# A change to a kernel

A Trainium2 kernel in raw Bass. Each change is traced through the code before it is run; then its result is given, and at the end why.

## The inputs

From the reference program:

~~~python
kernel_name = 'mk_macaron_d1_jaxref_r8_9aa959'
~~~

The reference program's inputs, by name, type and shape:

~~~text
L0_attn_x: float32 [8, 512, 128]
L0_attn_w_q: float32 [128, 128]
L0_attn_w_k: float32 [128, 32]
L0_attn_w_v: float32 [128, 32]
L0_attn_w_o: float32 [128, 128]
L0_ffn_ln1_w: float32 [128]
L0_ffn_ln1_b: float32 [128]
L0_ffn_w_qkv: float32 [128, 384]
L0_ffn_w_proj: float32 [128, 128]
L0_ffn_ln2_w: float32 [128]
L0_ffn_ln2_b: float32 [128]
L0_ffn_gate_w: float32 [128, 8]
L0_ffn_gate_b: float32 [8]
L0_ffn_w1: float32 [8, 128, 512]
L0_ffn_w2: float32 [8, 512, 128]
~~~

## The kernel

This version passes the check below. Parts that the changes do not touch are left out, as marked.

~~~python
from collections import namedtuple
from contextlib import ExitStack
import numpy as np
import concourse.bass as bass
from concourse import mybir
F32 = mybir.dt.float32
F32R = mybir.dt.float32r
U32 = mybir.dt.uint32
ALU = mybir.AluOpType
ACT = mybir.ActivationFunctionType
AX = mybir.AxisListType
P = 128
B, S, D = 8, 512, 128
H, HD = 16, 8
QT = S // P
NT = B * QT
G, J = 4, 4
NG = B * G
KV = 4
E, HID = 8, 512
HT = HID // P
V1 = HD + 1
NBLK = NT + E
# ... lines 24 to 39 stand in the diff
    pass
def sems(ctx, nc, tag, names):
    handles, fields, values = [], [], []
    for entry in names.split():
        name, _, n = entry.partition(":")
        new = [nc.alloc_semaphore(name=f"{tag}_{name}{i}") for i in range(int(n or 1))]
# ... lines 46 to 53 left out
def layer_norm(dve, c, s, value, src, dst, var_ready, std_ready, count):
    nc = c.nc
    dve.sem_inc(s.held, 1)
    for t in range(QT):
        ins = nc.vector.bn_stats(c.stats[:, t, :], src(t))
    ins.then_inc(s.ln, 1)
    dve.wait_ge(s.ln, value + 1)
    dve.sem_inc(s.held, 1)
    for t in range(QT):
        ins = nc.vector.bn_aggr(c.moments[:, t, :], c.stats[:, t, :])
    ins.then_inc(s.ln, 1)
    dve.wait_ge(s.ln, value + 2)
    nc.vector.tensor_scalar(c.vareps[:, :], c.moments[:, :, 1], EPS, None, ALU.add).then_inc(var_ready, 1)
# ... lines 67 to 69 left out
    for t in range(QT):
        ins = nc.vector.tensor_scalar(dst(t), src(t), c.moments[:, t, 0:1], c.rstd[:, t:t + 1],
                                      ALU.subtract, ALU.mult)
    ins.then_inc(s.ln, 1)
# ... lines 74 to 76 left out
    c.nc.scalar.activation(c.std[:, :], c.vareps[:, :], ACT.Sqrt).then_inc(std_ready, 1)
def setup(nc, c, a):
    with ExitStack() as ctx:
        s = sems(ctx, nc, "set", "weights x zeroed swapped spread")
        block = ctx.enter_context(nc.Block())
# ... lines 82 to 96 stand in the diff
                (c.w2[:, :].rearrange("p (g n) -> p g n", g=E * HT), a["w2"].rearrange("e (k p) n -> p (e k) n", p=P)),
            ]
            c.late_loads = len(late) + NBLK // 8
            for b in range(B):
                sp.dma_start(cols(c.X, b * S, S).rearrange("p (t d) -> p t d", t=QT),
                             a["x"][b].rearrange("(t p) d -> p t d", p=P)).then_inc(s.x, 16)
            for dst, src in loads:
                sp.dma_start(dst, src).then_inc(s.weights, 16)
            for dst, src in late:
                sp.dma_start(dst, src).then_inc(c.late, 16)
            sp.wait_ge(s.zeroed, 1)
            for k in range(NBLK // 8):
                sp.dma_start(c.sorted_x[k * 8 * P:(k + 1) * 8 * P, :].rearrange("(p r) d -> p (r d)", p=P),
                             c.N[:, 0:8 * D]).then_inc(c.late, 16)
            sp.wait_ge(s.x, 16 * B)
        @block.gpsimd
        def _(pool):
# ... lines 114 to 117 left out
            nc.gpsimd.affine_select(out=c.ident[:, :], in_=c.ident[:, :], compare_op=ALU.not_equal, fill=1.0,
                                    base=0, pattern=[[-1, P]], channel_multiplier=1)
            nc.gpsimd.affine_select(out=c.upper[:, :], in_=c.upper[:, :], compare_op=ALU.is_gt, fill=0.0,
                                    base=0, pattern=[[1, P]], channel_multiplier=-1)
            nc.gpsimd.iota(c.blocks_i[:, :], pattern=[[1, NBLK]], base=0, channel_multiplier=0)
            nc.gpsimd.iota(c.thresh_i[:, :], pattern=[[P, NT]], base=0, channel_multiplier=0)
            nc.gpsimd.iota(c.down_i[:, :], pattern=[[-1, E]], base=E, channel_multiplier=0).then_inc(s.spread, 1)
        @block.vector
        def _(dve):
# ... lines 127 to 133 stand in the diff
            dve.wait_ge(s.spread, 2)
# ... lines 135 to 147 stand in the diff
            c.N[:, t * D:(t + 1) * D], None,
            c.sorted_y[:, :], bass.IndirectOffsetOnAxis(ap=c.pos[:, t:t + 1], axis=0)).then_inc(gathered, 16)
def combine(dve, c, s, b, gathered, count):
    dve.wait_ge(gathered, count)
    n, y, x = (cols(v, b * S, S) for v in (c.N, c.Y, c.X))
    c.nc.vector.tensor_tensor(n, n, y, ALU.add).then_inc(s.summed, 1)
    dve.wait_ge(s.summed, b + 1)
# ... lines 155 to 165 stand in the diff
        hi = [w[:, 1024:1536], w[:, 1536:2048]]
        lo = [w[:, 2048:2560], w[:, 2560:3072]]
# ... lines 168 to 181 stand in the diff
                for b in range(B):
                    gather_outputs(pool, c, b, s.gathered)
                    pool.wait_ge(s.gathered, 16 * QT * (b + 1))
            if stage == 0:
# ... lines 186 to 192 stand in the diff
                if gather:
                    combine(dve, c, s, b, s.gathered, 16 * QT * (b + 1))
                    dve.wait_ge(s.combined, b + 1)
                if ffn:
                    layer_norm(dve, c, s, b * 8, lambda t: cols(c.X, b * S + t * D, D),
                               lambda t: cols(c.Y, b * S + t * D, D), s.var, s.std, 2 * b)
                    wait(dve, s.transposed, b)
                    layer_norm(dve, c, s, b * 8 + 4, lambda t: cols(c.Y, b * S + t * D, D),
                               lambda t: n_sb[:, t * D:(t + 1) * D], s.var, s.std, 2 * b + 1)
                else:
                    wait(dve, s.transposed, b)
                    layer_norm(dve, c, s, b * 4, lambda t: cols(c.X, b * S + t * D, D),
                               lambda t: n_sb[:, t * D:(t + 1) * D], s.var, s.std, b)
# ... lines 206 to 241 stand in the diff
                    nc.scalar.activation(zT, T[:, :], ACT.Identity, bias=c.ln[:, 1:2],
# ... lines 243 to 277 stand in the diff
                pe.wait_ge(s.ln, b * 4 * norms + 4 * norms)
                wait(pe, s.zT, b)
                for t in range(QT):
                    ins = nc.tensor.transpose(T[:, t * P:(t + 1) * P], n_sb[:, t * D:(t + 1) * D], c.ident[:, :])
                ins.then_inc(s.transposed, 1)
                pe.wait_ge(s.zT, b + 1)
# ... lines 284 to 314 stand in the diff
    BANKS = 3
# ... lines 316 to 408 stand in the diff
            def next_bank():
# ... lines 410 to 437 stand in the diff
                bank = next_bank()
                pe.wait_ge(s.out_copied, n + 1)
                for t in range(QT):
                    ins = nc.tensor.transpose(bank[:, t * P:(t + 1) * P], c.outT[:, t * P:(t + 1) * P], c.ident[:, :])
# ... lines 442 to 577 stand in the diff
        block = ctx.enter_context(nc.Block())
        w = c.work
        a_sb, aT, n_sb, uT = w[:, 0:512], w[:, 512:1024], w[:, 1024:1536], w[:, 1536:2048]
        T, pp, T2, lp = c.bank[0], c.bank[1], c.bank[2], c.bank[3]
        weight = c.wproj if ffn else c.wo
        res = c.Y if ffn else c.X
        def ahead(eng, body):
# ... lines 585 to 589 left out
        def _(pool):
            def stage_in(b):
                wait(pool, s.turned, b)
                nc.gpsimd.tensor_copy(a_sb, cols(c.N, b * S, S)).then_inc(s.staged, 1)
            stage_in(0)
            stage_in(1)
            with pool.Fori(1, B - 1) as b:
                stage_in(b + 1)
        @block.tensor
        def _(pe):
            def project_out(b):
                pe.wait_ge(s.staged, b + 1)
                wait(pe, s.aT, b)
                for t in range(QT):
                    ins = nc.tensor.transpose(T[:, t * P:(t + 1) * P], a_sb[:, t * P:(t + 1) * P], c.ident[:, :])
                ins.then_inc(s.turned, 1)
                pe.wait_ge(s.aT, b + 1)
                wait(pe, s.added, b)
                for t in range(QT):
                    ins = nc.tensor.matmul(pp[:, t * P:(t + 1) * P], aT[:, t * P:(t + 1) * P], weight[:, :],
                                           start=True, stop=True)
                ins.then_inc(s.proj, 1)
            def gate(b):
                pe.wait_ge(s.ln, 4 * b + 4)
                wait(pe, s.uT, b)
                for t in range(QT):
                    ins = nc.tensor.transpose(T2[:, t * P:(t + 1) * P], n_sb[:, t * P:(t + 1) * P], c.ident[:, :])
                ins.then_inc(s.nT, 1)
                pe.wait_ge(s.uT, b + 1)
                wait(pe, s.logged, b)
# ... lines 620 to 622 left out
                ins.then_inc(s.logit, 1)
            def body(b, more):
                if more:
                    project_out(b + 1)
                if ffn:
                    gate(b)
# ... lines 629 to 636 left out
            def body(b, more):
                if more:
                    copy_in(b + 1)
                if ffn:
                    square_root(act, c, s.var, s.std, b)
                    act.wait_ge(s.nT, b + 1)
                    wait(act, s.logit, b)
                    nc.scalar.activation(uT, T2[:, :], ACT.Identity, bias=c.ln[:, 3:4],
                                         scale=c.ln[:, 2:3]).then_inc(s.uT, 1)
                    nc.scalar.activation(cols(c.N, b * S, S), n_sb, ACT.Copy).then_inc(s.kept, 1)
# ... lines 647 to 678 left out
        block = ctx.enter_context(nc.Block())
# ... lines 680 to 686 left out
        nblk, ends, base = small[:, 64:72], small[:, 72:80], small[:, 80:88]
# ... lines 688 to 733 left out
        def _(pe):
            pe.wait_ge(s.onehot, 1)
            nc.tensor.matmul(rank_ps[:, 0:TE], c.upper[:, :], onehot, start=True, stop=True).then_inc(s.counted, 1)
            nc.tensor.matmul(tot_ps[:, 0:TE], c.ones[:, :], onehot, start=True, stop=True).then_inc(s.counted, 1)
        @block.gpsimd
        def _(pool):
            pool.wait_ge(s.positions, 1)
            for t in range(NT):
                nc.gpsimd.indirect_dma_start(
                    c.sorted_x[:, :], bass.IndirectOffsetOnAxis(ap=c.pos[:, t:t + 1], axis=0),
                    c.N[:, t * D:(t + 1) * D], None).then_inc(s.scattered, 16)
            pool.wait_ge(s.scattered, 16 * NT)
def experts(nc, c, stage):
    with ExitStack() as ctx:
        s = sems(ctx, nc, f"e{stage}", "loaded:4 turned uT hidden gelu hidden_turned hT out out_copied stored:4")
        block = ctx.enter_context(nc.Block())
        w = c.work
        ring = 4
        turns = NBLK // ring
# ... lines 753 to 770 left out
        def _(sp):
            def load(i, r, k):
                wait(sp, s.turned, i - ring + 1)
                sp.dma_start(x_sb[r], c.sorted_x[bass.ds(i * P, P), :]).then_inc(s.loaded[r], 16)
            def step(i, r, k):
                if exists(i + 3):
                    load(i + 3, (r + 3) % ring, k)
            for i in range(3):
                load(i, i, 0)
            blocks(sp, step)
        @block.gpsimd
        def _(pool):
            def step(i, r, k):
                pool.wait_ge(s.out_copied, i + 1)
                pool.dma_start(c.sorted_y[bass.ds(i * P, P), :], y_sb[r]).then_inc(s.stored[r], 16)
            blocks(pool, step)
            for r in range(ring):
                pool.wait_ge(s.stored[r], 16 * NBLK // ring)
        @block.tensor
        def _(pe):
            def turn(i, r, k):
                pe.wait_ge(s.loaded[r], 16 * (k + 1))
                wait(pe, s.uT, i - 1)
                nc.tensor.transpose(Tp[r % 2][:, 0:P], x_sb[r], c.ident[:, :]).then_inc(s.turned, 1)
# ... lines 795 to 831 left out
        def _(act):
# ... lines 833 to 837 left out
            def gelu(i, par):
                act.wait_ge(s.hidden, i + 1)
                wait(act, s.hidden_turned, i - 1)
                nc.scalar.activation(h_sb[par], hp[par][:, :], ACT.Gelu_apprx_tanh).then_inc(s.gelu, 1)
            def step(i, r, k):
                if exists(i + 2):
                    affine(i + 2, r % 2)
                if exists(i + 1):
                    gelu(i + 1, (r + 1) % 2)
# ... lines 847 to 851 left out
        def _(dve):
            def step(i, r, k):
                dve.wait_ge(s.hidden_turned, i + 1)
                wait(dve, s.out, i - 1)
                nc.vector.tensor_copy(hT[r % 2], hTp[r % 2][:, :]).then_inc(s.hT, 1)
                dve.wait_ge(s.out, i + 1)
                wait(dve, s.stored[r], 16 * k)
                nc.vector.tensor_copy(y_sb[r], yp[r % 2][:, 0:D]).then_inc(s.out_copied, 1)
            blocks(dve, step)
def finish(nc, c, out):
    with ExitStack() as ctx:
        s = sems(ctx, nc, "fin", "gathered:8 summed combined stored")
        block = ctx.enter_context(nc.Block())
        @block.gpsimd
        def _(pool):
            for b in range(B):
                gather_outputs(pool, c, b, s.gathered[b])
        @block.vector
        def _(dve):
            for b in range(B):
                combine(dve, c, s, b, s.gathered[b], 16 * QT)
        @block.sync
        def _(sp):
            for b in range(B):
                sp.wait_ge(s.combined, b + 1)
                sp.dma_start(out[b].rearrange("(t p) d -> p t d", p=P),
                             cols(c.X, b * S, S).rearrange("p (t d) -> p t d", t=QT)).then_inc(s.stored, 16)
            sp.wait_ge(s.stored, 16 * B)
def build(nc, a, out):
    with ExitStack() as ctx:
        def sb(name, shape, dt=F32):
            return ctx.enter_context(nc.sbuf_tensor(name, shape, dt))
        c = Core()
        c.nc = nc
# ... lines 886 to 900 stand in the diff
        c.maxima = sb("maxima", [P, 32])
        c.maxT = sb("maxT", [16, 4 * P], F32R)
        c.zero_rows = sb("zero_rows", [2, SLOT])
        c.recip = sb("recip", [P, QT * J])
        c.logits, c.reset = sb("logits", [P, NT * E]), sb("reset", [P, E * NT])
# ... lines 906 to 916 stand in the diff
        for stage, ffn in enumerate((True, False, True)):
            project(nc, c, stage, ffn, gather=stage == 1)
            attend(nc, c, stage, ffn)
            finish_attention(nc, c, stage, ffn)
# ... lines 921 to 923 left out
        finish(nc, c, out)
def rope_tables():
    half = HD // 2
    inv = (np.float32(1.0) / np.float32(10000.0) ** (np.arange(half, dtype=np.float32) * np.float32(2.0) / np.float32(HD)))
# ... lines 928 to 944 stand in the diff
        arrays[f"in_{k}"] = v
        args[k] = nc.dram_tensor(f"in_{k}", v.shape, mybir.dt.from_np(v.dtype), kind="ExternalInput").ap()
    out = nc.dram_tensor("out_x", (B, S, D), F32, kind="ExternalOutput").ap()
    build(nc, args, out)
    r = run_bass_kernel_spmd(nc, [arrays], core_ids=[0])
    return r.results[0]["out_x"]
~~~

## The check

Each version is built for the chip and then run in the instruction-level simulator with its race detector on. The run must end, and the outputs must be finite and agree with the reference within bounds. A version can fail by a data race, a semaphore race, a deadlock, NaN or inf, wrong values, a read of memory that it has not written, or a refusal by the build. The simulator fills memory that was never written with NaN and refuses most reads of bytes that still belong to an earlier tile. The race detector takes semaphore waits and drains, with what follows from them, as order. Queue order serves between TensorE's matmuls and transposes, except in the row-tile case below; on another engine it does not order a compute instruction's write after an earlier compute instruction's read, whatever the distance. It also counts as data races, when nothing orders them, two engines on one PSUM bank and 32-partition quadrant, reads included; two matmuls from different row tiles of one tiling mode into one bank and quadrant; and two Pool instructions in which different Q7 cores both read or both write the same 16 partitions, the cores being counted from each operand's start partition. A wait on an engine's compute instruction covers its earlier compute instructions. Most reads of SBUF or PSUM bytes last written under another tensor's name are refused, padding included.

## Change 1, to the kernel above

~~~diff
--- before.py
+++ after.py
@@ -24,16 +24,19 @@
 EPS = 1e-5
 SCALE = float(1.0 / np.sqrt(HD))
 MROW = 32
-SLOT = J * S
+PAIRS = J // 2
+SLOT = PAIRS * S
+TILE = 64
+ROWS = 4 * HD
+VCOLS = G * QT * J * V1
+STORES = 16 * 4
 def wait(eng, sem, value):
     if isinstance(value, int) and value <= 0:
         return
     eng.wait_ge(sem, value)
 def batches(eng, body):
-    body(0)
-    with eng.Fori(1, B - 1) as b:
+    for b in range(B):
         body(b)
-    body(B - 1)
 def cols(tile, start, n):
     return tile[:, bass.ds(start, n)]
 class Core:
@@ -82,15 +85,16 @@
         @block.sync
         def _(sp):
             loads = [
-                (c.wqkv[:, :], a["w_qkv"]),
+                (c.wqk[:, :], a["w_qk"]), (c.wv_ffn[:, :], a["w_v_ffn"]),
                 (c.ln[:, 0:1], a["ln1_w"].rearrange("(p o) -> p o", o=1)),
                 (c.ln[:, 1:2], a["ln1_b"].rearrange("(p o) -> p o", o=1)),
                 (c.ln[:, 2:3], a["ln2_w"].rearrange("(p o) -> p o", o=1)),
                 (c.ln[:, 3:4], a["ln2_b"].rearrange("(p o) -> p o", o=1)),
-                (c.wq[:, :], a["w_q"]), (c.wk[:, :], a["w_k"]),
             ]
             late = [
-                (c.wproj[:, :], a["w_proj"]), (c.wv[:, :], a["w_v"]), (c.wo[:, :], a["w_o"]),
+                (c.wproj[:, :], a["w_proj"]),
+                (c.wqk_mid[:, :], a["w_qk_mid"]), (c.wqk_rot[:, :], a["w_qk_rot"]),
+                (c.wv[:, :], a["w_v"]), (c.wo[:, :], a["w_o"]),
                 (c.gate_w[:, :], a["gate_w"]), (c.cos[:, :], a["cos"]), (c.sin[:, :], a["sin"]),
                 (c.gate_b[:, :], a["gate_b"].rearrange("(o e) -> o e", o=1).broadcast_to((P, E))),
                 (c.w1[:, :].rearrange("p (e n) -> p e n", e=E), a["w1"].rearrange("e p n -> p e n")),
@@ -127,7 +131,7 @@
             nc.vector.memset(c.N[:, 0:8 * D], 0.0).then_inc(s.zeroed, 1)
             nc.vector.memset(c.zero_rows[:, :], 0.0)
             nc.vector.memset(c.reset[:, :], 1.0).then_inc(s.swapped, 1)
-            nc.vector.memset(c.vstage[:, :], 1.0)
+            nc.vector.memset(c.V[:, :], 1.0)
             nc.vector.memset(c.bank[7], 0.0)
             dve.wait_ge(s.swapped, 1)
             nc.vector.memset(c.reset[:, :].rearrange("p (e t) -> p e t", e=E)[:, :, 0:1], 0.0)
@@ -135,13 +139,7 @@
             nc.vector.tensor_copy(c.blocks[:, :], c.blocks_i[:, :])
             nc.vector.tensor_copy(c.thresh[:, :], c.thresh_i[:, :])
             nc.vector.tensor_copy(c.down[:, :], c.down_i[:, :])
-            dve.wait_ge(s.weights, 16 * 7)
-            for w, sw in ((c.wq, c.wq_sw), (c.wk, c.wk_sw)):
-                wv = w[:, :].rearrange("p (h t c) -> p h t c", t=2, c=HD // 2)
-                sv = sw[:, :].rearrange("p (h t c) -> p h t c", t=2, c=HD // 2)
-                for t in range(2):
-                    ins = nc.vector.tensor_copy(sv[:, :, t, :], wv[:, :, 1 - t, :])
-            ins.then_inc(s.swapped, 1)
+            dve.wait_ge(s.weights, 16 * 6)
 def gather_outputs(pool, c, b, gathered):
     for t in range(QT * b, QT * (b + 1)):
         pool.indirect_dma_start(
@@ -155,11 +153,10 @@
     c.nc.vector.scalar_tensor_tensor(out=x, in0=n, scalar=0.5, in1=x, op0=ALU.mult, op1=ALU.add)\
         .then_inc(s.combined, 1)
 def project(nc, c, stage, ffn, gather):
-    rows_k = P if ffn else KV * HD
     norms = 2 if ffn else 1
     with ExitStack() as ctx:
         s = sems(ctx, nc, f"p{stage}", "ln held var std transposed zT qk_ready v_ready "
-                 "hi lo v_staged stored:2 rot v_stored gathered summed combined rings")
+                 "hi lo v_staged stored:2 rot gathered summed combined rings")
         block = ctx.enter_context(nc.Block())
         w = c.work
         n_sb, zT = w[:, 0:512], w[:, 512:1024]
@@ -168,14 +165,13 @@
         rot = [w[:, 3072:3584], w[:, 3584:4096]]
         rot2 = [w[:, 4096:4608], w[:, 4608:5120]]
         T, qkp, vp, swp = c.bank[0], [c.bank[1], c.bank[2]], c.bank[3], [c.bank[4], c.bank[5]]
-        rows = [P, rows_k]
         if ffn:
-            wts = [c.wqkv[:, 0:D], c.wqkv[:, D:2 * D]]
-            wv = c.wqkv[:, 2 * D:3 * D]
+            wts = [c.wqk[:, 0:D], c.wqk[:, D:2 * D]]
+            wv, nv = c.wv_ffn[:, :], D
         else:
-            wts = [c.wq[:, :], c.wk[:, :]]
-            wv = c.wv[:, :]
-        wsw = [c.wq_sw[:, :], c.wk_sw[:, :]]
+            wts = [c.wqk_mid[:, 0:D], c.wqk_mid[:, D:2 * D]]
+            wv, nv = c.wv[:, :], KV * HD
+        wsw = [c.wqk_rot[:, 0:D], c.wqk_rot[:, D:2 * D]]
         @block.gpsimd
         def _(pool):
             if gather:
@@ -186,7 +182,9 @@
                 nc.gpsimd.memset(c.Q[:, :].bitcast(F32), 0.0)
                 nc.gpsimd.memset(c.K[:, :].bitcast(F32), 0.0).then_inc(s.rings, 1)
                 pool.wait_ge(s.rings, 1)
-                nc.gpsimd.memset(c.K[MROW:MROW + 2, :].bitcast(F32), -1.0)
+                for tile in range(2):
+                    r = TILE * tile + ROWS
+                    nc.gpsimd.memset(c.K[r:r + 2, :].bitcast(F32), -1.0)
         @block.vector
         def _(dve):
             def norm(b):
@@ -206,36 +204,29 @@
             def low_parts(b):
                 if not ffn:
                     for i in range(2):
-                        r = rows[i]
                         dve.wait_ge(s.qk_ready, 2 * b + i + 1)
                         wait(dve, s.lo, 2 * b)
-                        nc.vector.tensor_tensor(rot[i][0:r, :], qkp[i][0:r, :], c.cos[0:r, :], ALU.mult)
-                        nc.vector.tensor_tensor(rot2[i][0:r, :], swp[i][0:r, :], c.sin[0:r, :], ALU.mult).then_inc(s.rot, 1)
+                        nc.vector.tensor_tensor(rot[i], qkp[i], c.cos[:, :], ALU.mult)
+                        nc.vector.tensor_tensor(rot2[i], swp[i], c.sin[:, :], ALU.mult).then_inc(s.rot, 1)
                     for i in range(2):
-                        r = rows[i]
                         dve.wait_ge(s.rot, 4 * b + i + 1)
-                        nc.vector.tensor_tensor(rot[i][0:r, :], rot[i][0:r, :], rot2[i][0:r, :], ALU.add).then_inc(s.rot, 1)
+                        nc.vector.tensor_tensor(rot[i], rot[i], rot2[i], ALU.add).then_inc(s.rot, 1)
                 for i in range(2):
-                    r = rows[i]
                     dve.wait_ge(s.hi, 2 * b + i + 1)
-                    wait(dve, s.stored[i], 16 * 2 * b)
+                    wait(dve, s.stored[i], STORES * b)
                     full = qkp[i] if ffn else rot[i]
-                    nc.vector.tensor_tensor(lo[i][0:r, :].bitcast(F32R), full[0:r, :], hi[i][0:r, :],
-                                            ALU.subtract).then_inc(s.lo, 1)
+                    nc.vector.tensor_tensor(lo[i].bitcast(F32R), full, hi[i], ALU.subtract).then_inc(s.lo, 1)
             norm(0)
-            for b in (0,):
-                norm(b + 1)
+            for b in range(B):
+                if b + 1 < B:
+                    norm(b + 1)
                 low_parts(b)
-            with dve.Fori(1, B - 1) as b:
-                norm(b + 1)
-                low_parts(b)
-            low_parts(B - 1)
         @block.scalar
         def _(act):
             def roots(b):
                 for k in range(norms):
                     square_root(act, c, s.var, s.std, norms * b + k)
-            def evacuate(b, last=False):
+            def evacuate(b):
                 act.wait_ge(s.transposed, b + 1)
                 wait(act, s.v_ready, b)
                 if ffn:
@@ -243,35 +234,29 @@
                                          scale=c.ln[:, 0:1]).then_inc(s.zT, 1)
                 else:
                     nc.scalar.activation(zT, T[:, :], ACT.Copy).then_inc(s.zT, 1)
-                if not last:
+                if b + 1 < B:
                     roots(b + 1)
                 for i in range(2):
-                    r = rows[i]
-                    wait(act, s.stored[i], 16 * 2 * b)
+                    wait(act, s.stored[i], STORES * b)
                     if ffn:
                         act.wait_ge(s.qk_ready, 2 * b + i + 1)
                         full = qkp[i]
                     else:
                         act.wait_ge(s.rot, 4 * b + i + 3)
                         full = rot[i]
-                    nc.scalar.activation(hi[i][0:r, :].bitcast(F32R), full[0:r, :], ACT.Copy).then_inc(s.hi, 1)
+                    nc.scalar.activation(hi[i].bitcast(F32R), full, ACT.Copy).then_inc(s.hi, 1)
                 act.wait_ge(s.v_ready, b + 1)
-                wait(act, s.stored[0], 16 * 2 * b)
-                wait(act, s.v_staged, b * QT)
-                wait(act, s.v_stored, 16 * b)
-                vs = c.vstage[:, :].rearrange("p (g k j e) -> p g k j e", g=G, k=QT, j=J)
+                vs = cols(c.V, b * VCOLS, VCOLS).rearrange("p (g k j e) -> p g k j e", g=G, k=QT, j=J)
                 for t in range(QT):
-                    src = vp[:, t * P:t * P + (D if ffn else KV * HD)]
+                    src = vp[:, t * P:t * P + nv]
                     if ffn:
                         src = src.rearrange("p (g j d) -> p g j d", g=G, j=J)
                     else:
                         src = src.rearrange("p (g j d) -> p g j d", g=G, j=1).broadcast_to((P, G, J, HD))
                     nc.scalar.activation(vs[:, :, t, :, 0:HD], src, ACT.Copy).then_inc(s.v_staged, 1)
             roots(0)
-            evacuate(0)
-            with act.Fori(1, B - 1) as b:
+            for b in range(B):
                 evacuate(b)
-            evacuate(B - 1, last=True)
         @block.tensor
         def _(pe):
             def body(b):
@@ -284,31 +269,31 @@
                 wait(pe, s.lo, 2 * b)
                 for i in range(2):
                     if not ffn:
-                        nc.tensor.matmul(swp[i][0:rows[i], :], wsw[i], zT, start=True, stop=True)
-                    nc.tensor.matmul(qkp[i][0:rows[i], :], wts[i], zT, start=True, stop=True).then_inc(s.qk_ready, 1)
+                        nc.tensor.matmul(swp[i], wsw[i], zT, start=True, stop=True)
+                    nc.tensor.matmul(qkp[i], wts[i], zT, start=True, stop=True).then_inc(s.qk_ready, 1)
                 wait(pe, s.v_staged, b * QT)
-                nv = D if ffn else KV * HD
                 for t in range(QT):
                     ins = nc.tensor.matmul(vp[:, t * P:t * P + nv], zT[:, t * P:(t + 1) * P], wv, start=True, stop=True)
                 ins.then_inc(s.v_ready, 1)
             batches(pe, body)
         @block.sync
         def _(sp):
+            def store(scratch, b, first, step, src, done):
+                for part in (first, first + step):
+                    dst = scratch[b * G:(b + 1) * G, :, part * HD:(part + 1) * HD, :]
+                    sp.dma_start(dst.rearrange("g t d (a n) -> (g t) (d a) n", a=PAIRS), src).then_inc(done, 16)
             def body(b):
-                for i in range(2):
-                    sp.wait_ge(s.hi, 2 * b + i + 1)
-                    sp.dma_start(c.qk_scratch[bass.ds(b * 4 + 2 * i, 1), 0:rows[i], :].rearrange("o r n -> (o r) n"),
-                                 hi[i][0:rows[i], :]).then_inc(s.stored[i], 16)
-                    sp.wait_ge(s.lo, 2 * b + i + 1)
-                    sp.dma_start(c.qk_scratch[bass.ds(b * 4 + 2 * i + 1, 1), 0:rows[i], :].rearrange("o r n -> (o r) n"),
-                                 lo[i][0:rows[i], :]).then_inc(s.stored[i], 16)
-                sp.wait_ge(s.v_staged, (b + 1) * QT)
-                sp.dma_start(c.v_scratch[bass.ds(b * G, G), :, :].rearrange("g p n -> p g n"),
-                             c.vstage[:, :].rearrange("p (g n) -> p g n", g=G)).then_inc(s.v_stored, 16)
+                sp.wait_ge(s.hi, 2 * b + 1)
+                store(c.q_scratch, b, 0, 1, hi[0], s.stored[0])
+                sp.wait_ge(s.hi, 2 * b + 2)
+                store(c.k_scratch, b, 0, 2, hi[1], s.stored[1])
+                sp.wait_ge(s.lo, 2 * b + 1)
+                store(c.q_scratch, b, 2, 1, lo[0], s.stored[0])
+                sp.wait_ge(s.lo, 2 * b + 2)
+                store(c.k_scratch, b, 1, 2, lo[1], s.stored[1])
             batches(sp, body)
             for i in range(2):
-                sp.wait_ge(s.stored[i], 32 * B)
-            sp.wait_ge(s.v_stored, 16 * B)
+                sp.wait_ge(s.stored[i], STORES * B)
             if stage == 0:
                 sp.wait_ge(c.late, 16 * c.late_loads)
 class Ring:
@@ -316,93 +301,68 @@
     PROLOGUE = 33
     STEP = 18
     def __init__(self):
-        self.base, self.first, self.n = 0, 0, 0
+        self.n = 0
     @classmethod
     def before(cls, n):
-        if isinstance(n, int) and n == 0:
-            return cls.PROLOGUE
-        return cls.PROLOGUE - 1 + cls.STEP * n
-    def batch(self, b):
-        if not isinstance(b, int) or b:
-            self.base, self.first, self.n = self.before(G * b), (self.PROLOGUE - 1) % self.BANKS, 0
-    def turn(self):
-        n = self.n
-        self.n += 1
-        return self.base + n, (self.first + n) % self.BANKS
+        return cls.PROLOGUE - 1 + cls.STEP * n if n else cls.PROLOGUE
+    def turn(self, n=1):
+        first = self.n
+        self.n += n
+        return first, first % self.BANKS
 def attend(nc, c, stage, ffn):
     with ExitStack() as ctx:
-        s = sems(ctx, nc, f"t{stage}", "filled freed max_hi max_rows:4 loaded:4 v_loaded:4 "
+        s = sems(ctx, nc, f"t{stage}", "filled freed max_hi max_rows:4 loaded:4 "
                  "scores probs pv out_copied recip")
         block = ctx.enter_context(nc.Block())
-        LOADS = 9
+        LOADS = 6
         ring = [c.bank[0], c.bank[1], c.bank[2]]
         scp = [c.pair[0], c.pair[1]]
         outp = c.bank[7]
         prob = c.work[:, :].rearrange("p (r j n) -> p r j n", r=4, j=J)
-        q4 = c.Q[:, :].rearrange("p (s j n) -> p s j n", s=4, j=J)
-        k4 = c.K[:, :].rearrange("p (s j n) -> p s j n", s=4, j=J)
-        v4 = c.V[:, :].rearrange("p (s k j e) -> p s k j e", s=4, k=QT, j=J)
-        def where(b, g, ahead):
-            b2, g2 = b + (g + ahead) // G, (g + ahead) % G
-            if isinstance(b, int) and b2 >= B:
-                return None
-            return b2, g2, G * b2 + g2
+        q4 = c.Q[:, :].rearrange("p (s a n) -> p s a n", s=4, a=PAIRS)
+        k4 = c.K[:, :].rearrange("p (s a n) -> p s a n", s=4, a=PAIRS)
+        v4 = c.V[:, :].rearrange("p (b g k j e) -> p b g k j e", b=B, g=G, k=QT, j=J)
+        def head(t4, slot, j):
+            r = TILE * (j % 2)
+            return t4[r:r + ROWS + 2, slot, j // 2, :]
+        def mcol(n, j, qt):
+            return 16 * (n % 2) + 8 * (j % 2) + 4 * (j // 2) + qt
         @block.sync
         def _(sp):
-            def load(b, g, n):
+            def load(n):
                 wait(sp, s.scores, 8 * (n - 3))
-                done = s.loaded[g]
-                for i, ring in enumerate((q4, k4)):
-                    for part in range(4):
-                        hl = part // 2 if i == 0 else part % 2
-                        src = c.qk_scratch[bass.ds(b * 4 + 2 * i + hl, 1), :, :]
-                        if ffn or i == 0:
-                            src = src[:, g * J * HD:(g + 1) * J * HD, :].rearrange("o (j d) n -> (o d) j n", j=J)
-                        else:
-                            src = src[:, g * HD:(g + 1) * HD, :].rearrange("o (j d) n -> (o d) j n", j=1)\
-                                .broadcast_to((HD, J, S))
-                        sp.dma_start(ring[part * HD:(part + 1) * HD, g, :, :].bitcast(F32), src).then_inc(done, 16)
-                sp.dma_start(c.Q[MROW:MROW + 2, g * SLOT:(g + 1) * SLOT].bitcast(F32), c.zero_rows[:, :]).then_inc(done, 16)
-            def rows_of_max(b, g, n):
-                if isinstance(n, int) and n == 0:
+                g = n % G
+                for t4, scratch in ((q4, c.q_scratch), (k4, c.k_scratch)):
+                    for tile in range(2):
+                        sp.dma_start(t4[TILE * tile:TILE * tile + ROWS, g, :, :].bitcast(F32),
+                                     scratch[n, tile, :, :].rearrange("r (a n) -> r a n", a=PAIRS)).then_inc(s.loaded[g], 16)
+                for tile in range(2):
+                    r = TILE * tile + ROWS
+                    sp.dma_start(c.Q[r:r + 2, g * SLOT:(g + 1) * SLOT].bitcast(F32), c.zero_rows[:, :]).then_inc(s.loaded[g], 16)
+            def rows_of_max(n):
+                g = n % G
+                if n == 0:
                     sp.wait_ge(s.freed, 17)
-                elif isinstance(n, int) and n == NG - 1:
+                elif n == NG - 1:
                     sp.wait_ge(s.freed, Ring.before(n - 1) + 1)
                 else:
                     sp.wait_ge(s.freed, Ring.before(n - 1) + 5)
                 for i in range(2):
-                    sp.dma_start(c.Q[MROW + i:MROW + i + 1, g * SLOT:(g + 1) * SLOT].bitcast(F32).rearrange("o (r n) -> o r n", n=P),
-                                 c.maxT[:, (2 * (g % 2) + i) * P:(2 * (g % 2) + i + 1) * P].bitcast(F32))\
-                        .then_inc(s.max_rows[g], 16)
+                    for tile in range(2):
+                        r = TILE * tile + ROWS + i
+                        sp.dma_start(c.Q[r:r + 1, g * SLOT:(g + 1) * SLOT].bitcast(F32).rearrange("o (a n) -> o a n", n=P),
+                                     c.maxT[8 * tile:8 * tile + 8, (2 * (g % 2) + i) * P:(2 * (g % 2) + i + 1) * P].bitcast(F32))\
+                            .then_inc(s.max_rows[g], 16)
             for n in range(3):
-                load(0, n, n)
-            rows_of_max(0, 0, 0)
-            def body(b):
-                for g in range(G):
-                    ahead = where(b, g, 3)
-                    if ahead:
-                        load(*ahead)
-                    nxt = where(b, g, 1)
-                    if nxt:
-                        rows_of_max(*nxt)
-            batches(sp, body)
+                load(n)
+            rows_of_max(0)
+            for n in range(NG):
+                if n + 3 < NG:
+                    load(n + 3)
+                if n + 1 < NG:
+                    rows_of_max(n + 1)
             for g in range(G):
-                sp.wait_ge(s.max_rows[g], 32 * B)
-        @block.gpsimd
-        def _(pool):
-            def load_v(b, g, n):
-                wait(pool, s.pv, 4 * (n - 3))
-                pool.dma_start(c.V[:, g * QT * J * V1:(g + 1) * QT * J * V1],
-                               c.v_scratch[bass.ds(b * G + g, 1), :, :].rearrange("o p n -> (o p) n"))\
-                    .then_inc(s.v_loaded[g], 16)
-            for n in range(3):
-                load_v(0, n, n)
-            def body(b):
-                for g in range(G):
-                    ahead = where(b, g, 3)
-                    if ahead:
-                        load_v(*ahead)
-            batches(pool, body)
+                sp.wait_ge(s.max_rows[g], 64 * B)
         @block.tensor
         def _(pe):
             turns = Ring()
@@ -410,28 +370,26 @@
                 u, k = turns.turn()
                 wait(pe, s.freed, u - Ring.BANKS + 1)
                 return ring[k]
-            def max_scores(b, g, n, j, qt):
-                nc.tensor.matmul(next_bank(), q4[:, g, j, qt * P:(qt + 1) * P], k4[:, g, j, :],
+            def max_scores(n, qt, j):
+                nc.tensor.matmul(next_bank(), head(q4, n % G, j)[:, qt * P:(qt + 1) * P], head(k4, n % G, j),
                                  start=True, stop=True).then_inc(s.filled, 1)
-            def turn_max(b, g, n):
-                wait(pe, s.freed, 16 if isinstance(n, int) and n == 0 else Ring.before(n - 1))
-                nc.tensor.transpose(next_bank()[0:16, 0:P], c.maxima[:, 16 * (g % 2):16 * (g % 2) + 16],
+            def turn_max(n):
+                wait(pe, s.freed, 16 if n == 0 else Ring.before(n - 1))
+                nc.tensor.transpose(next_bank()[0:16, 0:P], c.maxima[:, 16 * (n % 2):16 * (n % 2) + 16],
                                     c.ident[:, :]).then_inc(s.filled, 1)
-            def scores(b, g, n, kt, half):
-                w = 2 * (4 * n + kt) + half
-                wait(pe, s.probs, w - 1)
+            def scores(n, kt, half):
+                wait(pe, s.probs, 2 * (4 * n + kt) + half - 1)
                 for i in range(2):
                     j = 2 * half + i
-                    ins = nc.tensor.matmul(scp[half][:, i * S:(i + 1) * S], k4[:, g, j, kt * P:(kt + 1) * P],
-                                           q4[:, g, j, :], start=True, stop=True)
+                    ins = nc.tensor.matmul(scp[half][:, i * S:(i + 1) * S], head(k4, n % G, j)[:, kt * P:(kt + 1) * P],
+                                           head(q4, n % G, j), start=True, stop=True)
                 ins.then_inc(s.scores, 1)
-            def weigh(b, g, n, kt):
+            def weigh(n, kt):
                 pe.wait_ge(s.probs, 2 * (4 * n + kt) + 2)
                 if kt == 0:
-                    pe.wait_ge(s.v_loaded[g], 16 * (b + 1))
                     wait(pe, s.out_copied, n)
                 for j in range(J):
-                    ins = nc.tensor.matmul(outp[32 * j:32 * j + V1, :], v4[:, g, kt, j, :], prob[:, kt, j, :],
+                    ins = nc.tensor.matmul(outp[32 * j:32 * j + V1, :], v4[:, n // G, n % G, kt, j, :], prob[:, kt, j, :],
                                            start=(kt == 0), stop=(kt == QT - 1))
                 ins.then_inc(s.pv, 1)
             def turn_out(n):
@@ -442,136 +400,117 @@
                 ins.then_inc(s.filled, 1)
             for n in range(2):
                 pe.wait_ge(s.loaded[n], 16 * LOADS)
-                for j in range(J):
-                    for qt in range(QT):
-                        max_scores(0, n, n, j, qt)
+                for qt in range(QT):
+                    for j in range(J):
+                        max_scores(n, qt, j)
                 if n == 0:
-                    turn_max(0, 0, 0)
-            def step(b, g, kt, before):
-                n = G * b + g
-                ahead = where(b, g, 2)
+                    turn_max(0)
+            def step(n, kt):
+                more = n + 2 < NG
                 if kt == 0:
-                    pe.wait_ge(s.max_rows[g], 32 * (b + 1))
-                    if ahead:
-                        pe.wait_ge(s.loaded[ahead[1]], 16 * LOADS * (ahead[0] + 1))
-                    nxt = where(b, g, 1)
-                if ahead:
-                    max_scores(*ahead, kt, 0)
-                scores(b, g, n, kt, 0)
-                if ahead:
-                    max_scores(*ahead, kt, 1)
-                scores(b, g, n, kt, 1)
-                if ahead:
-                    max_scores(*ahead, kt, 2)
-                if before:
-                    weigh(*before)
-                if ahead:
-                    max_scores(*ahead, kt, 3)
-                if kt == 0 and nxt:
-                    turn_max(*nxt)
-                if kt == 2 and not (isinstance(b, int) and n == 0):
+                    pe.wait_ge(s.max_rows[n % G], 64 * (n // G + 1))
+                    if more:
+                        pe.wait_ge(s.loaded[(n + 2) % G], 16 * LOADS * ((n + 2) // G + 1))
+                if more:
+                    max_scores(n + 2, kt, 0)
+                    max_scores(n + 2, kt, 1)
+                scores(n, kt, 0)
+                if more:
+                    max_scores(n + 2, kt, 2)
+                    max_scores(n + 2, kt, 3)
+                scores(n, kt, 1)
+                if kt:
+                    weigh(n, kt - 1)
+                elif n:
+                    weigh(n - 1, QT - 1)
+                if kt == 0 and n + 1 < NG:
+                    turn_max(n + 1)
+                if kt == 2 and n:
                     turn_out(n - 1)
-            def body(b):
-                turns.batch(b)
-                for g in range(G):
-                    for kt in range(QT):
-                        if kt:
-                            before = (b, g, G * b + g, kt - 1)
-                        elif g:
-                            before = (b, g - 1, G * b + g - 1, QT - 1)
-                        elif isinstance(b, int) and b == 0:
-                            before = None
-                        else:
-                            before = (b - 1, G - 1, G * b - 1, QT - 1)
-                        step(b, g, kt, before)
-            batches(pe, body)
-            weigh(B - 1, G - 1, NG - 1, QT - 1)
+            for n in range(NG):
+                for kt in range(QT):
+                    step(n, kt)
+            weigh(NG - 1, QT - 1)
             turn_out(NG - 1)
         @block.scalar
         def _(act):
             def copy_out(n):
                 act.wait_ge(s.pv, 4 * n + 4)
-                if isinstance(n, int) and n == 0:
-                    pass
-                elif isinstance(n, int) and n >= NG - 1:
+                if n >= NG - 1:
                     act.wait_ge(s.freed, Ring.before(NG - 2) + 3)
-                elif isinstance(n, int) and n == NG - 2:
+                elif n == NG - 2:
                     act.wait_ge(s.freed, Ring.before(NG - 2) + 2)
-                else:
+                elif n:
                     act.wait_ge(s.freed, Ring.before(n) + 14)
                 nc.scalar.activation(c.outT[:, :], outp[:, :], ACT.Copy).then_inc(s.out_copied, 1)
-            def body(b):
-                for g in range(G):
-                    n = G * b + g
-                    for kt in range(QT):
-                        if kt == 1 and not (isinstance(b, int) and n == 0):
-                            copy_out(n - 1)
-                        for half in range(2):
-                            t = 4 * n + kt
-                            act.wait_ge(s.scores, 2 * t + half + 1)
-                            wait(act, s.pv, t - 3)
-                            nc.scalar.activation(prob[:, kt, 2 * half:2 * half + 2, :], scp[half][:, :]
-                                                 .rearrange("p (j n) -> p j n", j=2), ACT.Exp,
-                                                 scale=SCALE).then_inc(s.probs, 1)
-            batches(act, body)
+            for n in range(NG):
+                for kt in range(QT):
+                    if kt == 1 and n:
+                        copy_out(n - 1)
+                    for half in range(2):
+                        t = 4 * n + kt
+                        act.wait_ge(s.scores, 2 * t + half + 1)
+                        wait(act, s.pv, t - 3)
+                        nc.scalar.activation(prob[:, kt, 2 * half:2 * half + 2, :], scp[half][:, :]
+                                             .rearrange("p (j n) -> p j n", j=2), ACT.Exp,
+                                             scale=SCALE).then_inc(s.probs, 1)
             copy_out(NG - 1)
         @block.vector
         def _(dve):
             turns = Ring()
-            def next_bank():
+            def take_max(n, qt):
+                j = 0
+                while j < J:
+                    pair = turns.n % Ring.BANKS < Ring.BANKS - 1 and j < J - 1 and not (j == 2 and turns.n % Ring.BANKS == 0)
+                    m = 2 if pair else 1
+                    u, k = turns.turn(m)
+                    dve.wait_ge(s.filled, u + m)
+                    lo, hi = mcol(n, j, qt), mcol(n, j + m - 1, qt)
+                    dst = c.maxima[:, lo:lo + 1]
+                    if pair:
+                        step = hi - lo
+                        dst = c.maxima[:, min(lo, hi):max(lo, hi) + 1]
+                        dst = dst[:, ::abs(step)]
+                        if step < 0:
+                            dst = dst[:, ::-1]
+                    nc.vector.tensor_reduce(dst, c.banks[:, k * S:(k + m) * S].rearrange("p (m n) -> p m n", m=m),
+                                            AX.X, ALU.max).then_inc(s.freed, m)
+                    j += m
+            def split_max(n):
+                if n >= 2:
+                    dve.wait_ge(s.max_rows[(n - 2) % 4], 64 * ((n - 2) // 4 + 1))
                 u, k = turns.turn()
                 dve.wait_ge(s.filled, u + 1)
-                return ring[k]
-            def take_max(b, g, n, j, qt):
-                k = 16 * (g % 2) + 4 * j + qt
-                nc.vector.tensor_reduce(c.maxima[:, k:k + 1], next_bank(), AX.X, ALU.max).then_inc(s.freed, 1)
-            def split_max(b, g, n):
-                if isinstance(n, int):
-                    if n >= 2:
-                        dve.wait_ge(s.max_rows[(n - 2) % 4], 32 * ((n - 2) // 4 + 1))
-                elif g >= 2:
-                    dve.wait_ge(s.max_rows[g - 2], 32 * (b + 1))
-                else:
-                    dve.wait_ge(s.max_rows[g + 2], 32 * b)
-                bank = next_bank()
-                hi = c.maxT[:, 2 * (g % 2) * P:(2 * (g % 2) + 1) * P]
-                lo = c.maxT[:, (2 * (g % 2) + 1) * P:(2 * (g % 2) + 2) * P]
-                nc.vector.tensor_copy(hi, bank[0:16, 0:P]).then_inc(s.max_hi, 1)
+                hi = c.maxT[:, 2 * (n % 2) * P:(2 * (n % 2) + 1) * P]
+                lo = c.maxT[:, (2 * (n % 2) + 1) * P:(2 * (n % 2) + 2) * P]
+                nc.vector.tensor_copy(hi, ring[k][0:16, 0:P]).then_inc(s.max_hi, 1)
                 dve.wait_ge(s.max_hi, n + 1)
-                nc.vector.tensor_tensor(lo, bank[0:16, 0:P], hi.bitcast(F32), ALU.subtract).then_inc(s.freed, 1)
-            def normalise(b, g, n):
-                turned = next_bank().rearrange("p (t j r) -> p t j r", t=QT, j=J)
+                nc.vector.tensor_tensor(lo, ring[k][0:16, 0:P], hi.bitcast(F32), ALU.subtract).then_inc(s.freed, 1)
+            def normalise(n):
+                u, k = turns.turn()
+                dve.wait_ge(s.filled, u + 1)
+                turned = ring[k].rearrange("p (t j r) -> p t j r", t=QT, j=J)
                 rec = c.recip[:, :].rearrange("p (t j) -> p t j", t=QT)
                 nc.vector.reciprocal(rec, turned[:, :, :, HD]).then_inc(s.recip, 1)
                 dve.wait_ge(s.recip, n + 1)
-                dst = cols(c.N, b * S, S).rearrange("p (t g j d) -> p t g j d", t=QT, g=G, j=J)[:, :, g, :, :]
+                dst = cols(c.N, n // G * S, S).rearrange("p (t g j d) -> p t g j d", t=QT, g=G, j=J)[:, :, n % G, :, :]
                 nc.vector.tensor_tensor(dst, turned[:, :, :, 0:HD],
                                         rec.rearrange("p t (j o) -> p t j o", o=1).broadcast_to((P, QT, J, HD)),
                                         ALU.mult).then_inc(s.freed, 1)
             for n in range(2):
-                for j in range(J):
-                    for qt in range(QT):
-                        take_max(0, n, n, j, qt)
+                for qt in range(QT):
+                    take_max(n, qt)
                 if n == 0:
-                    split_max(0, 0, 0)
-            def body(b):
-                turns.batch(b)
-                for g in range(G):
-                    n = G * b + g
-                    ahead, nxt = where(b, g, 2), where(b, g, 1)
-                    for kt in range(QT):
-                        if ahead:
-                            for qt in range(QT):
-                                take_max(*ahead, kt, qt)
-                        if kt == 0 and nxt:
-                            split_max(*nxt)
-                        if kt == 2 and not (isinstance(b, int) and n == 0):
-                            if g:
-                                normalise(b, g - 1, n - 1)
-                            else:
-                                normalise(b - 1, G - 1, n - 1)
-            batches(dve, body)
-            normalise(B - 1, G - 1, NG - 1)
+                    split_max(0)
+            for n in range(NG):
+                for kt in range(QT):
+                    if n + 2 < NG:
+                        take_max(n + 2, kt)
+                    if kt == 0 and n + 1 < NG:
+                        split_max(n + 1)
+                    if kt == 2 and n:
+                        normalise(n - 1)
+            normalise(NG - 1)
 def finish_attention(nc, c, stage, ffn):
     with ExitStack() as ctx:
         s = sems(ctx, nc, f"o{stage}", "staged turned aT proj added ln held var std nT uT logit logged kept")
@@ -886,15 +825,14 @@
         c.late = ctx.enter_context(nc.semaphore("late"))
         c.X, c.Y, c.N = (sb(n, [P, B * S]) for n in ("X", "Y", "N"))
         c.Q, c.K = sb("Q", [P, 4 * SLOT], F32R), sb("K", [P, 4 * SLOT], F32R)
-        c.V = sb("V", [P, 4 * QT * J * V1])
-        c.work = sb("work", [P, 4 * SLOT])
+        c.V = sb("V", [P, B * VCOLS])
+        c.work = sb("work", [P, QT * J * S])
         c.outT = sb("outT", [P, S])
         c.w1, c.w2 = sb("w1", [P, E * HID]), sb("w2", [P, E * HID])
-        c.wqkv, c.wproj, c.wq, c.wo = sb("wqkv", [P, 3 * D]), sb("wproj", [P, D]), sb("wq", [P, D]), sb("wo", [P, D])
-        c.wq_sw, c.wk, c.wk_sw, c.wv = sb("wq_sw", [P, D]), sb("wk", [P, KV * HD]), sb("wk_sw", [P, KV * HD]), sb("wv", [P, KV * HD])
+        c.wqk, c.wv_ffn, c.wproj, c.wo = sb("wqk", [P, 2 * D]), sb("wv_ffn", [P, D]), sb("wproj", [P, D]), sb("wo", [P, D])
+        c.wqk_mid, c.wqk_rot, c.wv = sb("wqk_mid", [P, 2 * D]), sb("wqk_rot", [P, 2 * D]), sb("wv", [P, KV * HD])
         c.gate_w, c.gate_b, c.ln = sb("gate_w_sb", [P, E]), sb("gate_b_sb", [P, E]), sb("ln", [P, 4])
         c.cos, c.sin = sb("cos_sb", [P, S]), sb("sin_sb", [P, S])
-        c.vstage = sb("vstage", [P, G * QT * J * V1])
         c.stats, c.moments = sb("stats", [P, QT, 6]), sb("moments", [P, QT, 2])
         c.vareps, c.std, c.rstd = sb("vareps", [P, QT]), sb("std", [P, QT]), sb("rstd", [P, QT])
         c.ident, c.upper, c.ones = sb("ident", [P, P]), sb("upper", [P, P]), sb("ones", [P, P])
@@ -906,11 +844,11 @@
         c.pos, c.expert_at = sb("pos", [P, NT], U32), sb("expert_at", [1, NBLK], U32)
         c.blocks_i, c.thresh_i, c.down_i = sb("blocks_i", [P, NBLK], U32), sb("thresh_i", [P, NT], U32), sb("down_i", [P, E], U32)
         c.blocks, c.thresh, c.down = sb("blocks", [P, NBLK]), sb("thresh", [P, NT]), sb("down", [P, E])
-        banks = ctx.enter_context(nc.psum_tensor("banks", [P, 8 * 512], F32))
+        c.banks = banks = ctx.enter_context(nc.psum_tensor("banks", [P, 8 * 512], F32))
         c.bank = [banks[:, i * 512:(i + 1) * 512] for i in range(8)]
         c.pair = [banks[:, 3 * 512:5 * 512], banks[:, 5 * 512:7 * 512]]
-        c.qk_scratch = nc.dram_tensor("qk_scratch", [B * 4, P, S], F32).ap()
-        c.v_scratch = nc.dram_tensor("v_scratch", [B * G, P, QT * J * V1], F32).ap()
+        c.q_scratch = nc.dram_tensor("q_scratch", [NG, 2, ROWS, SLOT], F32).ap()
+        c.k_scratch = nc.dram_tensor("k_scratch", [NG, 2, ROWS, SLOT], F32).ap()
         c.sorted_x = nc.dram_tensor("sorted_x", [NBLK * P, D], F32).ap()
         c.sorted_y = nc.dram_tensor("sorted_y", [NBLK * P, D], F32).ap()
         setup(nc, c, a)
@@ -928,17 +866,31 @@
     freq = np.arange(S, dtype=np.float32)[None, :] * inv.astype(np.float32)[:, None]
     cos, sin = np.cos(freq).astype(np.float32), np.sin(freq).astype(np.float32)
     return (np.tile(np.concatenate([cos, cos]), (H, 1)), np.tile(np.concatenate([-sin, sin]), (H, 1)))
+def by_tile(heads):
+    return np.asarray(heads).reshape(G, PAIRS, 2, HD, -1).transpose(0, 2, 3, 1, 4).reshape(P, -1)
 def kernel(**inputs):
     import concourse.bacc as bacc
     from concourse.bass_utils import run_bass_kernel_spmd
     names = {
-        "x": "L0_attn_x", "w_q": "L0_attn_w_q", "w_k": "L0_attn_w_k", "w_v": "L0_attn_w_v", "w_o": "L0_attn_w_o",
-        "ln1_w": "L0_ffn_ln1_w", "ln1_b": "L0_ffn_ln1_b", "w_qkv": "L0_ffn_w_qkv", "w_proj": "L0_ffn_w_proj",
+        "x": "L0_attn_x", "w_v": "L0_attn_w_v", "w_o": "L0_attn_w_o",
+        "ln1_w": "L0_ffn_ln1_w", "ln1_b": "L0_ffn_ln1_b", "w_proj": "L0_ffn_w_proj",
         "ln2_w": "L0_ffn_ln2_w", "ln2_b": "L0_ffn_ln2_b", "gate_w": "L0_ffn_gate_w", "gate_b": "L0_ffn_gate_b",
         "w1": "L0_ffn_w1", "w2": "L0_ffn_w2",
     }
     data = {k: np.ascontiguousarray(inputs[v]) for k, v in names.items()}
-    data["cos"], data["sin"] = rope_tables()
+    w_qkv = np.asarray(inputs["L0_ffn_w_qkv"])
+    q_mid = np.asarray(inputs["L0_attn_w_q"])
+    k_mid = np.repeat(np.asarray(inputs["L0_attn_w_k"]).reshape(D, KV, 1, HD), J, axis=2).reshape(D, D)
+    def swapped(w):
+        return w.reshape(D, H, 2, HD // 2)[:, :, ::-1, :].reshape(D, D)
+    def columns(q, k):
+        return np.ascontiguousarray(np.concatenate([by_tile(q.T).T, by_tile(k.T).T], axis=1))
+    data["w_qk"] = columns(w_qkv[:, 0:D], w_qkv[:, D:2 * D])
+    data["w_v_ffn"] = np.ascontiguousarray(w_qkv[:, 2 * D:3 * D])
+    data["w_qk_mid"] = columns(q_mid, k_mid)
+    data["w_qk_rot"] = columns(swapped(q_mid), swapped(k_mid))
+    cos, sin = rope_tables()
+    data["cos"], data["sin"] = np.ascontiguousarray(by_tile(cos)), np.ascontiguousarray(by_tile(sin))
     nc = bacc.Bacc("TRN2", target_bir_lowering=False, num_devices=1)
     arrays, args = {}, {}
     for k, v in data.items():
~~~

### Trace

1. Inventory, in diff order.
 - Constants: SLOT 2048→1024, PAIRS 2, TILE 64, ROWS 32, VCOLS 576, STORES 64. `batches` is unrolled.
 - setup: six `loads`, a longer `late`, V memset to 1.0, the swap copies gone.
 - project: host-swapped weights, 128 rows everywhere, V written straight to `c.V`, Q/K stored to `q_scratch`/`k_scratch`, K's -1 rows at 32 and 96.
 - attend: unrolled over n; heads sit at partitions 0 and 64 with 34 rows; LOADS 6; max rows count 64; V loads gone; DVE reduces up to two banks at once.
 - build and kernel: sizes, names, host permutations.

2. setup counts. `loads` holds wqk, wv_ffn and four ln columns, six DMAs, and `dve.wait_ge(s.weights, 16 * 6)` matches. `late_loads` is computed from `len(late)`, and stage 0's SP waits on it before stage 1 reads wqk_mid, wqk_rot and wv. The lost second increment of `swapped` has no printed waiter; the printed wait is for 1.

3. Host permutation. `by_tile` reshapes to (g,a,t,d) and transposes to (g,t,d,a), so partition = 32g+16t+2d+a for head 4g+2a+t. `head` uses tile j%2 and pair j//2, hence j=2a+t, which agrees. `store` writes "(g t) (d a) n" in that partition order. Strides merge: g is 2·32·1024 and t is 32·1024; d is 1024 and a is 512. The destination is [8,16,512] against a [128,512] source, with equal element counts and order. The passing code already pairs [1,16,128] with [16,128], so shapes need not be identical there; whether a real dimension split is accepted is not shown. cos, sin and the swapped weights take the same permutation, and k_mid repeats each KV head four times. Values line up.

4. Are hi/lo parts complete? q gets hi in parts 0,1 and lo in 2,3; k gets hi in 0,2 and lo in 1,3. All four products appear, and 4×8 rows fill the 32 scratch rows, so nothing unwritten is loaded.

5. project semaphores. Each batch adds 4 DMAs × 16 = 64 to each `stored[i]`. ACT waits 64b before writing hi(b), when no store of b on that semaphore is issued. Could DVE's wait before lo(b) be met by hi(b)'s early increments? It first waits `s.hi` 2b+i+1, which follows ACT's full wait. Closed there. The final wait 64·8 matches.

6. V. `v_stored` waits and the old vstage reuse wait vanish, but each b now has its own 576 columns, so no overwrite occurs within a stage. PE still waits `v_staged` b·QT before refilling `vp`. Setup's 1.0 remains in column e=8, because ACT writes only `0:HD`. attend indexes "b g k j e" as written; the Block boundary separates it from project, as for N and work.

7. K's -1 rows: the memsets at 32:34 and 96:98 follow `pool.wait_ge(s.rings, 1)`, so the whole-K memset is complete. Their partitions are disjoint. Loads write 0:32 and 64:96 only, so the -1 rows survive. Rows 34–63 and 98 up are never read.

8. Loads and max rows. Four data DMAs plus two zero DMAs make LOADS=6. load(4) waits scores 8, i.e. all of n=0; load(31) waits 224, all of n=27. Max rows: 4 DMAs = 64, and PE's wait for n=31 on slot 3 is 64·8=512. Column order: mcol = 8·tile+4a+qt, and maxT rows 8·tile..+8 unfold as (a,qt,p), which is the slot's order. rows_of_max(n) waits until split_max(n), after every max_scores(n) and so after the zero rows landed.

9. Ring numbering. Prologue: 16+1+16=33. Step 0 has 17 turns, so step 1 begins at 50 = 32+18. split_max(n+1) is turn before(n)+4, so the +5 wait fits; n=0 waits 17. turn_out(n-1) is turn +13, so +14 fits. In step 30 (before=572) there are no max turns: split is 572, normalise(29) 573, step 31's normalise(30) 574, the last 575. copy_out(30) waits 574 and copy_out(31) waits 575, both right.

10. Row tiles: can two row tiles write one bank unordered? max_scores alternates partitions 0 and 64, and bank u%3 is reused at u+3. `next_bank` waits freed u+1 for that fill, meaning DVE read turn u after `filled` reached u+1. The Trainium skill's tensor-engine page says MATMULs start and end in program order across packed tiles, so the count covers fill u. In scores, i=0 always goes from tile 0 to the first bank and i=1 from tile 64 to the second; reuse waits `probs`. The last-only increment covers both by the same order.

11. Is 34 rows at 64 legal? Lhs and rhs both start at 64 and fit a 64-row tile; output starts at partition 0, one bank of 512. The same page lists 64 among allowed starts.

12. DVE pairs. At turn 0: j=0,1 in banks 0,1, columns 0 and 8. Turn 2: j=2 alone, then j=3 at turn 3 alone. qt=1 starts at turn 4, bank 1: j=0,1 in banks 1,2; j=2 at turn 6, bank 0, is forced single. qt=2 at turn 8, bank 2: j=0 single, j=1,2 in banks 0,1 with columns 8+qt and 4+qt, so step -4: slice 4+qt..8+qt, stride 4, reversed, which puts j=1 at 8+qt. Correct. A pair never passes bank 2 or a transpose turn.

13. Deadlock by pairing? A pair u,u+1 needs fill u+1, which needs freed u-1; DVE has freed all turns below u. When scores(n,kt,0) stands between j=1 and j=2, it needs only `probs` of earlier tiles; ACT then needs earlier pv and the previous step's freed. No cycle.

14. Is incrementing `freed` by 2 legal? The Trainium skill's overview says compute semaphores step by 1, while the passing code uses 1 on compute throughout. That is a real question for the builder; `then_inc(sem, n)` takes an amount, and nothing printed refuses 2. Waits are all >=, so skipped values do no harm. A reversed destination is likewise a plain negative step.

15. DVE reuse. `recip` is rewritten 18 turns later behind `filled`, whose fill waited on freed; at the end, copy_out's waits 574 and 575 order it. maxT waits max_rows of n-2. maxima's half is overwritten after split_max(n) saw the transpose. outp refill waits out_copied n, and prob slots wait pv t-3.

16. Space: V grows by 16128 bytes less the 2304 of vstage, while Q and K shrink by 16384 bytes each, so the total falls.

17. Weighing. No race, wrong index or cycle was found. The riskiest new access is the alternating row tiles over three PSUM banks, closed by `wait(pe, s.freed, u - Ring.BANKS + 1)`. The remaining doubt is builder acceptance of the increment of 2, the reversed slice and the [8,16,512] DMA. The forecast is a pass.

Verdict before the run: it passes the check (chance of passing: 77 in 100).

### Result

The version passed the check. It also gave the right result on a Trainium2 chip.

## Why change 1 passed

A near version failed with a data race:

~~~text
RaceCondition: Single-core race (core 0)
READ(wv_ffn) without proper synchronization with prior op WRITE(wv_ffn) that updates late to 16, but this READ only waited on late >= 0. The prior op is SDMA packets on HWDGE queue of SP (qSPDynamicHW) engines 0,1,2,3,4,5,6,7,8,9,10,11,12,13,14,15 (#13 on engine 0).
Prior Instruction I-65 :  SP DMACopy out=[dt.float32@wv_ffn_set:[[128, 128], [1, 128]]] in=[dt.float32@in_w_v_ffn_set:[[128, 128], [1, 128]]] queue=qSPDynamicHW mode=Copy oob_is_err=True cce_op=AluOpType.bypass single_packet=False ant_dge_precooked=True  update:S[late]+=16
[cut]
~~~

From that version to this one:

~~~diff
--- before.py
+++ after.py
@@ -86,5 +86,5 @@
         def _(sp):
             loads = [
-                (c.wqk[:, :], a["w_qk"]),
+                (c.wqk[:, :], a["w_qk"]), (c.wv_ffn[:, :], a["w_v_ffn"]),
                 (c.ln[:, 0:1], a["ln1_w"].rearrange("(p o) -> p o", o=1)),
                 (c.ln[:, 1:2], a["ln1_b"].rearrange("(p o) -> p o", o=1)),
@@ -93,5 +93,5 @@
             ]
             late = [
-                (c.wv_ffn[:, :], a["w_v_ffn"]), (c.wproj[:, :], a["w_proj"]),
+                (c.wproj[:, :], a["w_proj"]),
                 (c.wqk_mid[:, :], a["w_qk_mid"]), (c.wqk_rot[:, :], a["w_qk_rot"]),
                 (c.wv[:, :], a["w_v"]), (c.wo[:, :], a["w_o"]),
@@ -140,5 +140,5 @@
             nc.vector.tensor_copy(c.thresh[:, :], c.thresh_i[:, :])
             nc.vector.tensor_copy(c.down[:, :], c.down_i[:, :])
-            dve.wait_ge(s.weights, 16 * 5)
+            dve.wait_ge(s.weights, 16 * 6)
 def gather_outputs(pool, c, b, gathered):
     for t in range(QT * b, QT * (b + 1)):
~~~

The easiest place to break was the new weight buffer `wv_ffn`. Stage 0 takes it at once through `wv, nv = c.wv_ffn[:, :], D`, while the only printed wait on `late` comes at the end of that stage's `project`: `if stage == 0: sp.wait_ge(c.late, 16 * c.late_loads)`. So the load must be complete before setup ends. Here it stands in `loads`, which counts `s.weights`: `wqk`, `wv_ffn` and four `ln` columns are six DMAs, 96 increments, and `dve.wait_ge(s.weights, 16 * 6)` asks for all of them before the setup block closes.

The near version put that entry in `late` and waited for `16 * 5`. Its message names I-65, the SP DMA into `wv_ffn` that "updates late to 16", and a read that "only waited on late >= 0". The reader is cut off; likely it is the stage 0 matmul into `vp`. The rule comes from the Trainium skill's DMA page: the full completion count on the DMA's own semaphore, and no partial count, shows that its data has landed. The code supplies which semaphore that is.

The other new risk, one bank written from partitions 0 and 64, is held by `wait(pe, s.freed, u - Ring.BANKS + 1)`.

The trace in hindsight. The forecast was right. Step 2 decides the place where the near version broke: six DMAs against `16 * 6`. It does not say that stage 0 reads `wv_ffn` before any printed wait on `late`, and step 17 ranks the PSUM row tiles as riskiest instead. Recounted: 64 per batch on `stored`, LOADS 6, 512 on `max_rows`, turns 33, 50, 572 and 575, pairs at turns 0, 4 and 9, V growth 16128 bytes. Steps 3 and 14 left builder acceptance open; the pass settles the split DMA, the reversed destination and `then_inc(s.freed, m)` with m=2. The Trainium skill's overview gives compute semaphores an increment of 1; this run, in the simulator and on the chip, worked with 2.

To carry over. When a change splits or renames a weight buffer and sorts its load between an early and a late semaphore, find the first stage that reads that name, check that the wait on that load's own semaphore comes before it, and recount the wait against the number of DMAs.
